# A change to a kernel

A Trainium2 kernel in Tile for eight cores. Each change is traced through the code before it is run; then its result is given, and at the end why.

## The inputs

From the reference program:

~~~python
kernel_name = 'mk_sandwich_d2_jaxref_r8_afba7b'
~~~

The reference program's inputs, by name, type and shape, before any split over the cores:

~~~text
L0_attn_embeddings: bfloat16 [16, 256, 128]
L0_attn_guidance_trajectories: bfloat16 [64, 128]
L0_ffn_gate_w: bfloat16 [8, 128]
L0_ffn_gate_b: bfloat16 [8]
L0_ffn_w1: bfloat16 [8, 512, 128]
L0_ffn_b1: bfloat16 [8, 512]
L0_ffn_w2: bfloat16 [8, 128, 512]
L0_ffn_b2: bfloat16 [8, 128]
L1_attn_w_q: bfloat16 [1024, 128]
L1_attn_w_kv: bfloat16 [128, 128]
L1_attn_w_out: bfloat16 [128, 1024]
L1_attn_ln_g: bfloat16 [128]
L1_attn_ln_b: bfloat16 [128]
L1_attn_lno_g: bfloat16 [128]
L1_attn_lno_b: bfloat16 [128]
L1_ffn_w1_w: bfloat16 [512, 128]
L1_ffn_w1_s: bfloat16 [512]
L1_ffn_w2_w: bfloat16 [512, 128]
L1_ffn_w2_s: bfloat16 [512]
L1_ffn_h1_w: bfloat16 [512, 512]
L1_ffn_h1_s: bfloat16 [512]
L1_ffn_h2_w: bfloat16 [512, 512]
L1_ffn_h2_s: bfloat16 [512]
L1_ffn_w3_w: bfloat16 [128, 512]
L1_ffn_w3_s: bfloat16 [128]
~~~

## The kernel

This version passes the check below. Parts that the changes do not touch are left out, as marked.

~~~python
import numpy as np
from concourse import mybir, bass
from concourse.replica_groups import CoreAddress, get_dma_mask_from_physical, logical_to_physical_core_id
F32 = mybir.dt.float32
BF = mybir.dt.bfloat16
U32 = mybir.dt.uint32
I32 = mybir.dt.int32
A = mybir.AluOpType
AF = mybir.ActivationFunctionType
AX = mybir.AxisListType.X
P = 128
EPS = 1e-5
LIMIT = 64.0 * 75.0 ** 2
def input_shard_spec():
    return {"L0_attn_embeddings": (("core_a", "core_b", "hbm"), None, None)}
def _band():
    S, W = 256, 8
    m = np.zeros((S, S), np.float32)
    for pos in range(1, S):
        w = min(pos, W)
        for k in range(W):
            idx = pos - W + k
            if idx < 0:
                continue
            j = k - (W - w)
            m[pos, idx] = np.float32(0.1) + np.float32(0.9) * np.float32(j) / np.float32(max(w - 1, 1)) if w > 1 else 0.1
    return m
def _consts():
    b = _band()
    return np.concatenate([b[0:P, 0:P].T, b[P:2 * P, 0:P].T, b[P:2 * P, P:2 * P].T], axis=1).astype(np.float32)
def _route(arm):
    base = arm.logical - arm.logical % 8
    root = logical_to_physical_core_id(base, arm.node_id_4)
    addr = CoreAddress.from_physical(root)
    masks = {r: get_dma_mask_from_physical(logical_to_physical_core_id(base + r, arm.node_id_4), root) for r in range(1, 8)}
    return addr.pnc, addr.rid, masks
def kernel(tc, ins, outs):
# ... lines 38 to 44 left out
    with ExitStack() as st:
        wp = st.enter_context(tc.sbuf_pool(name="wp", bufs=1))
        hpool = st.enter_context(tc.sbuf_pool(name="hpool", bufs=3))
        psh = [st.enter_context(tc.psum_pool(name=f"ps{h}", bufs=4)) for h in range(2)]
        def W(shape, name, dt=F32):
            return wp.tile(shape, dt, name=name)
        def PS(h, shape, name, dt=F32):
            return psh[h].tile(shape, dt, name=f"{name}_{h}", tag=f"one{h}")
# ... lines 53 to 66 left out
        epsb = W([P, 1], "epsb")
# ... lines 68 to 71 left out
        nc.vector.memset(ones_f[:], 1.0)
        def warm(n, h=0):
            wps = PS(h, [P, 512], "wps")
            for _ in range(n):
                tc.keep_in_program_order(nc.tensor.matmul(wps[:], lhsT=wrm[:, 0:P], rhs=wrm[:], start=True, stop=True))
# ... lines 77 to 85 left out
        idb = W([P, P], "idb", BF)
        nc.gpsimd.tensor_copy(out=idb[:], in_=IDt[:])
        ID = IDt[:]
# ... lines 89 to 98 left out
        def bcast(n, name):
            t = W([P, n], f"bc_{name}", BF)
            nc.gpsimd.dma_start(out=t[:], in_=ins[name][:].partition_broadcast(P))
            return t
        lnog, lnob = bcast(P, "L1_attn_lno_g"), bcast(P, "L1_attn_lno_b")
# ... lines 104 to 146 left out
        gt_ps = PS(0, [P, 64], "gt_ps")
        nc.tensor.transpose(out=gt_ps[:], in_=gh[:], identity=IDt[0:64, 0:64])
        ghT = W([P, 64], "ghT")
        nc.vector.tensor_copy(out=ghT[:], in_=gt_ps[:])
# ... lines 151 to 154 left out
        woC = W([P, 8, P], "woC", BF)
        fw1T = W([P, 512], "fw1T", BF)
        fw2T = W([P, 512], "fw2T", BF)
        fh1T = W([P, 4, 512], "fh1T", BF)
        fh2T = W([P, 4, 512], "fh2T", BF)
        fw3T = W([P, 4, P], "fw3T", BF)
        def gate_setup():
            gws = W([8, 1], "gws")
            nc.vector.reduce_sum(out=gws[:], in_=gw_b[:], axis=AX)
            gwc = W([8, P], "gwc")
            nc.vector.tensor_scalar(out=gws[:], in0=gws[:], scalar1=1.0 / P, scalar2=None, op0=A.mult)
            nc.vector.tensor_scalar(out=gwc[:], in0=gw_b[:], scalar1=gws[:, 0:1], scalar2=None, op0=A.subtract)
            gw_ps = PS(1, [P, 8], "gw_ps")
            nc.tensor.transpose(out=gw_ps[:], in_=gwc[:], identity=IDt[0:8, 0:8])
            nc.vector.tensor_copy(out=gwT[:], in_=gw_ps[:])
            mt_ps = PS(1, [P, 64], "mt_ps", BF)
            nc.tensor.transpose(out=mt_ps[:], in_=misc[:], identity=idb[0:64, 0:64])
            nc.vector.tensor_copy(out=mT[:], in_=mt_ps[:])
            nc.vector.memset(mcol[:, 0:1], 1.0 / P)
# ... lines 174 to 176 left out
        def mean_setup():
            mp = PS(0, [P, 12], "mp")
            for c in range(8):
                nc.tensor.matmul(mp[:, c:c + 1], lhsT=won[:, c * P:(c + 1) * P], rhs=mcol[:, 0:1], start=True, stop=True)
            for c in range(4):
                nc.tensor.matmul(mp[:, 8 + c:9 + c], lhsT=w3n[:, c * P:(c + 1) * P], rhs=mcol[:, 1:2], start=True, stop=True)
            nc.scalar.copy(out=wmean[:], in_=mp[:])
        def late_setup():
            for s in range(2):
                nc.gpsimd.tensor_copy(out=wkkT[:, 64 * s:64 * s + 64], in_=wkvT[:, 0, 0:64])
            nc.gpsimd.tensor_tensor(out=f3[:], in0=fw3R[:], in1=s3bc[:].unsqueeze(1).to_broadcast([P, 4, P]), op=A.mult)
            nc.gpsimd.tensor_tensor(out=fw1T[:], in0=fw1R[:, 0, :], in1=s1bc[:], op=A.mult)
            nc.gpsimd.tensor_tensor(out=fw2T[:], in0=fw2R[:, 0, :], in1=s2bc[:], op=A.mult)
            for wT, wR, sc in ((fh1T, fh1R, sh1bc), (fh2T, fh2R, sh2bc)):
                for c in range(4):
                    nc.gpsimd.tensor_tensor(out=wT[:, c, :], in0=wR[:, c, :], in1=sc[:], op=A.mult)
        def center_setup():
            nc.gpsimd.tensor_tensor(out=woC[:], in0=woT[:], in1=wmean[:, 0:8].unsqueeze(2).to_broadcast([P, 8, P]), op=A.subtract)
            nc.gpsimd.tensor_tensor(out=fw3T[:], in0=f3[:], in1=wmean[:, 8:12].unsqueeze(2).to_broadcast([P, 4, P]), op=A.subtract)
        nmax = W([1, 1], "nmax")
        kones = W([P, 1], "kones", BF)
        nc.vector.memset(kones[:], 1.0)
        def norm_setup():
            g2 = W([P, 2], "qg2")
            nc.gpsimd.tensor_tensor(out=g2[:], in0=mT[:, 32:34], in1=mT[:, 32:34], op=A.mult)
            g3 = W([P, 2], "qg3")
            nc.gpsimd.tensor_scalar(out=g3[:, 0:1], in0=g2[:, 0:1], scalar1=1.125, scalar2=None, op0=A.mult)
            nc.gpsimd.tensor_scalar(out=g3[:, 1:2], in0=g2[:, 1:2], scalar1=9.0, scalar2=None, op0=A.mult)
            wcol = W([P, 1], "wcol", BF)
            nc.gpsimd.tensor_tensor(out=wcol[:], in0=g3[:, 0:1], in1=g3[:, 1:2], op=A.add)
            sq = [wp.tile([P, 512], BF, name=f"wsq{k}", tag=f"TP0{k}01") for k in range(2)]
            for k in range(2):
                nc.gpsimd.tensor_tensor(out=sq[k][:], in0=wqT[:, 0, k * 512:(k + 1) * 512], in1=wqT[:, 0, k * 512:(k + 1) * 512], op=A.mult)
            G.update(wcol=wcol, wsq=sq)
        km = W([1, 2], "kmax")
        def query_mm():
            G["qn"] = qn = PS(1, [1, P], "qn")
            wcol, sq = G["wcol"], G["wsq"]
            for k in range(2):
                for j in range(8):
                    nc.tensor.matmul(qn[:, k * 64:(k + 1) * 64], lhsT=wcol[:], rhs=sq[k][:].rearrange("p (h j e) -> p j h e", h=8, j=8)[:, j], start=(j == 0), stop=(j == 7))
        def query_max():
            qh = W([1, 16], "qh")
            nc.vector.reduce_sum(out=qh[:], in_=G["qn"][:].rearrange("p (h e) -> p h e", e=8), axis=AX)
            nc.vector.reduce_max(out=nmax[:], in_=qh[:], axis=AX)
        def key_norm(h):
            kn = PS(0, [1, 256], f"kn{h}")
            nc.tensor.matmul(kn[:], lhsT=kones[:], rhs=H[h]["ks"][:], start=True, stop=True)
            nc.vector.reduce_max(out=km[:, h:h + 1], in_=kn[:], axis=AX)
        def check_norms():
            bd = W([1, 2], "bnd", I32)
            nc.gpsimd.tensor_scalar(out=bd[:], in0=km[:], scalar1=nmax[:, 0:1], scalar2=LIMIT, op0=A.mult, op1=A.is_le)
            safe = W([1, 1], "safe", I32)
            nc.gpsimd.tensor_tensor(out=safe[:], in0=bd[:, 0:1], in1=bd[:, 1:2], op=A.mult)
            return safe
        def exact_attention():
            with tc.For_i(0, 8, 1) as c:
                for h in range(2):
                    d = H[h]
                    kT, qT, v, aT = d["kT"], d["qT"], d["v"], d["aT"]
                    for t in range(2):
                        n = (t + 1) * P
                        qc = W([P, P], f"xq{t}{h}", BF)
                        nc.vector.tensor_copy(out=qc[:].unsqueeze(1), in_=qT[:, bass.ds(c, 1), t * P:(t + 1) * P])
                        sp = [PS(h, [P, 256], f"xsp{s}") for s in range(2)]
                        for s in range(2):
                            nc.tensor.matmul(sp[s][:, 0:n], lhsT=qc[64 * s:64 * s + 64, :], rhs=kT[64 * s:64 * s + 64, 0:n], start=True, stop=True)
                        sm = hpool.tile([P, 2, 256], F32, name="xsm", tag="hU")
                        for s in range(2):
                            nc.vector.tensor_copy(out=sm[:, s, 0:n], in_=sp[s][:, 0:n])
                        nc.gpsimd.affine_select(out=sm[:, :, t * P:n], in_=sm[:, :, t * P:n], pattern=[[0, 2], [-1, P]], compare_op=A.is_ge, fill=-3.0e38, base=0, channel_multiplier=1)
                        mx = W([P, 2], f"xmx{t}{h}")
                        nc.vector.reduce_max(out=mx[:], in_=sm[:, :, 0:n], axis=AX)
                        nb = W([P, 2], f"xnb{t}{h}")
                        nc.vector.tensor_scalar(out=nb[:], in0=mx[:], scalar1=-1.0 / 64, scalar2=None, op0=A.mult)
                        sum_ = W([P, 2], f"xsum{t}{h}")
                        E = wp.tile([P, 2, 256], BF, name=f"xE{t}{h}", tag=f"TP0{t}0{h}")
                        for s in range(2):
                            nc.scalar.activation(out=E[:, s, 0:n], in_=sm[:, s, 0:n], func=AF.Exp, scale=1.0 / 64, bias=nb[:, s:s + 1], accum_out=sum_[:, s:s + 1])
                        ep = PS(h, [P, 2, 2, P], "xep", BF)
                        for s in range(2):
                            for k in range(t + 1):
                                nc.tensor.transpose(out=ep[:, s, k, :], in_=E[:, s, k * P:(k + 1) * P], identity=idb[:])
                        eT = wp.tile([P, 2, 2, P], BF, name=f"xeT{t}{h}", tag=f"TP0{t}1{h}")
                        nc.vector.tensor_copy(out=eT[:, :, 0:t + 1, :], in_=ep[:, :, 0:t + 1, :])
                        av = PS(h, [P, 2, 64], "xav")
                        for s in range(2):
                            for k in range(t + 1):
                                nc.tensor.matmul(av[:, s, :], lhsT=eT[:, s, k, :], rhs=v[:, k, 0:64], start=(k == 0), stop=(k == t))
                        rc = W([P, 2], f"xrc{t}{h}")
                        nc.vector.reciprocal(out=rc[:], in_=sum_[:])
                        a = W([P, 2, 64], f"xa{t}{h}", BF)
                        nc.vector.tensor_tensor(out=a[:], in0=av[:], in1=rc[:].unsqueeze(2).to_broadcast([P, 2, 64]), op=A.mult)
                        ap = PS(h, [P, P], "xap", BF)
                        nc.tensor.transpose(out=ap[:], in_=a[:].rearrange("p s e -> p (s e)"), identity=idb[:])
                        nc.vector.tensor_copy(out=aT[:, bass.ds(c, 1), t * P:(t + 1) * P], in_=ap[:].unsqueeze(1))
        b1T = lambda e, c: mT[:, e * 4 + c:e * 4 + c + 1]
        lng, lnb = mT[:, 32:33], mT[:, 33:34]
        H = [dict() for _ in range(2)]
        G = dict()
        def stats(srcs, name):
            n = len(srcs)
            mv = W([P, n, 2], f"{name}_mv")
            for t, s in enumerate(srcs):
                bs = W([P, 6], f"{name}_bs{t}")
                nc.vector.bn_stats(out=bs[:], in_=s)
                nc.vector.bn_aggr(out=mv[:, t, :], in_=bs[:])
            return mv
        def rsqrt(src, name, n=2, scale=1.0, bias=None):
            tmp = W([P, n], f"{name}_l")
            dst = W([P, n], f"{name}_r")
            nc.scalar.activation(out=tmp[:], in_=src, func=AF.Ln, scale=scale, bias=(epsb if bias is None else bias)[:, 0:1])
            nc.scalar.activation(out=dst[:], in_=tmp[:], func=AF.Exp, scale=-0.5)
            return dst
        def rsqrt_pool(src, name, eng=nc.vector, n=2, scale=None, eps=EPS):
            tmp = W([P, n], f"{name}_l")
            dst = W([P, n], f"{name}_r")
            if scale is None:
                eng.tensor_scalar(out=tmp[:], in0=src, scalar1=eps, scalar2=None, op0=A.add)
            else:
                eng.tensor_scalar(out=tmp[:], in0=src, scalar1=scale, scalar2=eps, op0=A.mult, op1=A.add)
            nc.gpsimd.tensor_tensor(out=dst[:], in0=tmp[:], in1=mhalf[:, 0:n], op=A.pow)
            return dst
        def shift(mv, r, prev, name, n):
            t = W([P, n], f"{name}_t")
            nc.gpsimd.tensor_tensor(out=t[:], in0=mv, in1=r, op=A.mult)
            c = W([P, n], f"{name}_c")
            if prev is None:
                nc.gpsimd.tensor_scalar(out=c[:], in0=t[:], scalar1=-1.0, scalar2=None, op0=A.mult)
            else:
                nc.gpsimd.tensor_tensor(out=c[:], in0=prev, in1=t[:], op=A.subtract)
            return c
        R4 = range(4)
        def stageA():
            S = lambda shape, name, dt=F32: W(shape, f"A{name}", dt)
            mv = stats([x[:, t, :] for t in R4], "A1")
            r = rsqrt(mv[:, :, 1], "A1", 4)
            u = S([P, 4, P], "u")
            for t in R4:
                nc.vector.tensor_scalar(out=u[:, t, :], in0=x[:, t, :], scalar1=mv[:, t, 0:1], scalar2=r[:, t:t + 1], op0=A.subtract, op1=A.mult)
            dT = PS(1, [P, 4, P], "dT")
            df = PS(0, [P, 4, P], "df")
            for t in R4:
                last = t % 2 == 1
                nc.tensor.matmul(dT[:, t, :], lhsT=u[:, t, :], rhs=Dm[:], start=True, stop=last)
                if not last:
                    nc.tensor.matmul(dT[:, t, 127:128], lhsT=u[0:1, t + 1, :], rhs=Eb[:, 127:128], start=False, stop=True)
            for t in R4:
                last = t % 2 == 1
                nc.tensor.matmul(df[:, t, :], lhsT=Dm[:], rhs=u[:, t, :], start=True, stop=last)
                if not last:
                    nc.tensor.matmul(df[:, t, :], lhsT=Eb[:], rhs=u[0:1, t + 1, :], start=False, stop=True)
            dTs = S([P, 4, P], "dTs")
            nc.vector.tensor_copy(out=dTs[:, 0:2, :], in_=dT[:, 0:2, :])
            nc.scalar.copy(out=dTs[:, 2:4, :], in_=dT[:, 2:4, :])
            dots = PS(1, [P, 4, 64], "dots")
            for t in R4:
                nc.tensor.matmul(dots[:, t, :], lhsT=dTs[:, t, :], rhs=ghT[:], start=True, stop=True)
            warm(8, 1)
            m2 = S([P, 4], "m2")
            for t in R4:
                sq = S([P, P], f"sq{t}")
                nc.scalar.activation(out=sq[:], in_=df[:, t, :], func=AF.Square, accum_out=m2[:, t:t + 1])
            m2c = S([P, 4], "m2c")
            nc.vector.tensor_scalar(out=m2c[:], in0=m2[:], scalar1=1e-18, scalar2=None, op0=A.max)
            val = S([P, 4], "val")
            nc.vector.tensor_scalar(out=val[:], in0=m2[:], scalar1=1e-12, scalar2=None, op0=A.is_gt)
            lm = S([P, 4], "lm")
            nc.scalar.activation(out=lm[:], in_=m2c[:], func=AF.Ln)
            rn = S([P, 4], "rn")
            nc.scalar.activation(out=rn[:], in_=lm[:], func=AF.Exp, scale=-0.5)
            mx = S([P, 4], "mx")
            nc.vector.reduce_max(out=mx[:], in_=dots[:], axis=AX)
# ... lines 350 to 355 left out
            E = S([P, 4, 64], "E")
            se = S([P, 4], "se")
            for t in R4:
                nc.scalar.activation(out=E[:, t, :], in_=dots[:, t, :], func=AF.Exp, scale=sc[:, t:t + 1], bias=nb[:, t:t + 1])
            mag = S([P, 4], "mag")
            nc.scalar.activation(out=mag[:], in_=lm[:], func=AF.Exp, scale=0.5)
            e4 = S([P, 4], "e4")
            nc.scalar.activation(out=e4[:], in_=mag[:], func=AF.Exp, scale=-4.0)
            eT = PS(1, [64, 4, P], "eT")
            for t in R4:
                nc.tensor.transpose(out=eT[:, t, :], in_=E[:, t, :], identity=ID)
            warm(2)
            den = S([P, 4], "den")
# ... lines 369 to 373 left out
            R = S([P, 4, P + 1], "R")
# ... lines 375 to 419 left out
        def gate():
            S = lambda shape, name, dt=F32: W(shape, f"G{name}", dt)
# ... lines 422 to 484 left out
        def moe():
            S = lambda shape, name, dt=F32: W(shape, f"M{name}", dt)
            oh, xwT, ohb = G["oh"], G["xwT"], G["ohb"]
            acc = S([P, 4, P], "acc")
            def up(e):
                ht = hpool.tile([P, 4, 512], BF, name="hT")
                for c in R4:
                    hps = PS(c % 2, [P, 512], "hps")
                    o = (e % 2) * 512 + c * P
                    nc.tensor.matmul(hps[:], lhsT=w1T[e // 2][:, 0, o:o + P], rhs=xwT[:], start=True, stop=True)
                    if c < 3 or e % 2 == 1:
                        nc.scalar.activation(out=ht[:, c, :], in_=hps[:], func=AF.Relu, bias=b1T(e, c))
                    else:
                        nc.vector.tensor_scalar(out=ht[:, c, :], in0=hps[:], scalar1=b1T(e, c), scalar2=0.0, op0=A.add, op1=A.max)
                return ht
            def down(e, ht):
                for h in range(2):
                    yps = PS(h, [P, 2, P], "yps")
                    for k in range(2):
                        t = 2 * h + k
                        for c in R4:
                            nc.tensor.matmul(yps[:, k, :], lhsT=ht[:, c, t * P:(t + 1) * P], rhs=w2T[e // 2][:, c, (e % 2) * P:(e % 2 + 1) * P], start=(c == 0), stop=(c == 3))
                    for k in range(2):
                        t = 2 * h + k
                        nc.vector.scalar_tensor_tensor(out=acc[:, t, :], in0=yps[:, k, :], scalar=oh[:, t, e:e + 1], in1=acc[:, t, :], op0=A.mult, op1=A.add)
# ... lines 510 to 519 left out
            def up2(e, h):
                ht = hpool.tile([P, 4, 256], BF, name="hU")
# ... lines 522 to 533 left out
            def down2(e, h, ht):
                yps = PS(h, [P, 2, P], "yps")
                for k in range(2):
                    for c in R4:
                        nc.tensor.matmul(yps[:, k, :], lhsT=ht[:, c, k * P:(k + 1) * P], rhs=w2T[e // 2][:, c, (e % 2) * P:(e % 2 + 1) * P], start=(c == 0), stop=(c == 3))
                for k in range(2):
                    t = 2 * h + k
                    nc.vector.scalar_tensor_tensor(out=acc[:, t, :], in0=yps[:, k, :], scalar=oh[:, t, e:e + 1], in1=acc[:, t, :], op0=A.mult, op1=A.add)
            NJ = 5
# ... lines 543 to 551 left out
            def ln2_stats(h):
                mv = stats([acc[:, 2 * h + t, :] for t in range(2)], f"M2{h}")
                r = (rsqrt_pool if h else rsqrt)(mv[:, :, 1], f"M2{h}")
                H[h]["m2"] = (mv, r)
            def ln2_apply(h):
                mv, r = H[h]["m2"]
                for t in range(2):
                    nc.vector.scalar_tensor_tensor(out=x2[:, 2 * h + t, :], in0=acc[:, 2 * h + t, :], scalar=r[:, t:t + 1], in1=G["x1"][:, 2 * h + t, :], op0=A.mult, op1=A.add)
                c = shift(mv[:, :, 0], r[:], G["c"][h][:], f"M2{h}", 2)
                H[h].update(x=x2[:, 2 * h:2 * h + 2, :], c=c)
# ... lines 562 to 574 left out
        def ln3_stats(h):
            x2 = H[h]["x"]
            mv = stats([x2[:, t, :] for t in range(2)], f"T1{h}")
            if h:
                rr = rsqrt_pool(mv[:, :, 1], f"T1{h}", nc.gpsimd, scale=1.0 + EPS, eps=EPS * EPS)
            else:
                rr = rsqrt(mv[:, :, 1], f"T1{h}", scale=1.0 + EPS, bias=eps2b)
            H[h]["m3"] = (mv, rr)
        def TT(h):
            return lambda shape, name, dt=F32: W(shape, f"T{name}{h}", dt)
        def ln3_norm(h):
            d, S = H[h], TT(h)
            mv, rr = d["m3"]
            xn = S([P, 2, P], "xn", BF)
            for t in range(2):
                nc.vector.tensor_scalar(out=xn[:, t, :], in0=d["x"][:, t, :], scalar1=mv[:, t, 0:1], scalar2=rr[:, t:t + 1], op0=A.subtract, op1=A.mult)
            d["xn"] = xn
        def ln3_tr(h):
            d, S = H[h], TT(h)
            xn = d["xn"]
            xp = PS(1, [P, 2 * P], f"xp3{h}", BF)
            for t in range(2):
                nc.tensor.transpose(out=xp[:, t * P:(t + 1) * P], in_=xn[:, t, :], identity=idb[:])
            xT = S([P, 2 * P], "xT", BF)
            nc.vector.tensor_scalar(out=xT[:], in0=xp[:], scalar1=lng, scalar2=lnb, op0=A.mult, op1=A.add)
            d["xT"] = xT
        def k_proj(h):
            d, S = H[h], TT(h)
            kp = PS(1, [P, 2 * P], f"kp{h}")
            nc.tensor.matmul(kp[:], lhsT=wkkT[:], rhs=d["xT"][:], start=True, stop=True)
# ... lines 605 to 612 left out
            d["P0"] = [[wp.tile([P, 2, 256], BF, name=f"TP0{g}{s}{h}", tag=f"TP0{g}{s}{h}") for s in range(2)] for g in range(4)]
# ... lines 614 to 617 left out
        def q_mm(h, g):
            d = H[h]
            qp = PS(0 if h and g > 1 else 1, [P, 2, 256], f"qp{h}")
            for k in range(2):
                c = 2 * g + k
                nc.tensor.matmul(qp[:, k, :], lhsT=wqT[:, 0, c * P:(c + 1) * P], rhs=d["xT"][:], start=True, stop=True)
            d["qp"][g] = qp
        def q_cp(h, g):
            d = H[h]
            nc.vector.tensor_copy(out=d["qT"][:, 2 * g:2 * g + 2, :], in_=d["qp"][g][:])
        def v_mm(h):
            d = H[h]
            d["vp"] = PS(1 - h, [P, 2, 64], f"vp{h}")
            for t in range(2):
                nc.tensor.matmul(d["vp"][:, t, :], lhsT=d["xT"][:, t * P:(t + 1) * P], rhs=wkvT[:, 0, 64:128], start=True, stop=True)
        def v_cp(h):
            d = H[h]
            v = TT(h)([P, 2, 65], "v", BF)
            nc.gpsimd.memset(v[:, :, 64:65], 1.0)
            nc.vector.tensor_copy(out=v[:, :, 0:64], in_=d["vp"][:])
            d["v"] = v
        def s_mm(h, g):
            d = H[h]
            kT, qT = d["kT"], d["qT"]
            sps = [PS(h, [P, 2, 256], f"sp{s}") for s in range(2)]
            for k in range(2):
                for s in range(2):
                    nc.tensor.matmul(sps[s][:, k, :], lhsT=kT[64 * s:64 * s + 64, 0:P], rhs=qT[64 * s:64 * s + 64, 2 * g + k, :], start=True, stop=True)
            for s in range(2):
                p = d["P0"][g][s]
                nc.scalar.activation(out=p[:], in_=sps[s][:], func=AF.Exp, scale=1.0 / 64)
                nc.gpsimd.affine_select(out=p[:, :, 0:P], in_=p[:, :, 0:P], pattern=[[0, 2], [1, P]], compare_op=A.is_ge, fill=0.0, base=0, channel_multiplier=-1)
        def s_mm1(h, gg):
            d = H[h]
            kT, qT = d["kT"], d["qT"]
            sps = [PS(h, [P, 4, P], f"sq{s}") for s in range(2)]
            for k in range(4):
                for s in range(2):
                    nc.tensor.matmul(sps[s][:, k, :], lhsT=kT[64 * s:64 * s + 64, P:2 * P], rhs=qT[64 * s:64 * s + 64, 4 * gg + k, P:2 * P], start=True, stop=True)
            for s in range(2):
                p = d["P1"][gg][s]
                nc.scalar.activation(out=p[:], in_=sps[s][:], func=AF.Exp, scale=1.0 / 64)
                nc.gpsimd.affine_select(out=p[:], in_=p[:], pattern=[[0, 4], [1, P]], compare_op=A.is_ge, fill=0.0, base=0, channel_multiplier=-1)
        CH = ((0, 6), (6, 6), (12, 4))
        def av_mm(h, t, j):
            d = H[h]
            lo, n = CH[j]
            v, P0, P1 = d["v"], d["P0"], d["P1"]
            av = PS(h, [P, n, 65], "av")
            for i in range(n):
                c, s = (lo + i) // 2, (lo + i) % 2
                nc.tensor.matmul(av[:, i, :], lhsT=P0[c // 2][s][:, c % 2, t * P:(t + 1) * P], rhs=v[:, 0, :], start=True, stop=(t == 0))
                if t == 1:
                    nc.tensor.matmul(av[:, i, :], lhsT=P1[c // 4][s][:, c % 4, :], rhs=v[:, 1, :], start=False, stop=True)
            d["av"][t, j] = av
        def av_nm(h, t, j):
            d = H[h]
            lo, n = CH[j]
            av, rc, a = d["av"][t, j], d["rc"][t], d["a"][t]
            nc.vector.reciprocal(out=rc[:, lo:lo + n], in_=av[:, :, 64])
            nc.vector.tensor_tensor(out=a[:, lo:lo + n, :], in0=av[:, :, 0:64], in1=rc[:, lo:lo + n].unsqueeze(2).to_broadcast([P, n, 64]), op=A.mult)
        def a_tr(h, t):
            d = H[h]
            a, aT = d["a"][t], d["aT"]
            split = h == 1 and t == 1
            aps = PS(h, [P, 4 if split else 8, P], "aps", BF)
            apt = PS(h, [P, 4, P], "apt", BF) if split else aps[:, 4:8, :]
            for c in range(8):
                nc.tensor.transpose(out=aps[:, c, :] if c < 4 else apt[:, c - 4, :], in_=a[:, 2 * c:2 * c + 2, :], identity=idb[:])
            if h == 0 and t == 0:
                nc.vector.tensor_copy(out=aT[:, :, 0:P], in_=aps[:])
            elif not split:
                nc.scalar.copy(out=aT[:, :, t * P:(t + 1) * P], in_=aps[:])
            else:
                nc.scalar.copy(out=aT[:, 0:4, P:2 * P], in_=aps[:, 0:4, :])
                nc.vector.tensor_copy(out=aT[:, 4:8, P:2 * P], in_=apt[:])
        def fill(n, h):
            wps = PS(h, [P, 512], "wps")
            for _ in range(n):
                nc.tensor.matmul(wps[:], lhsT=wrm[:, 0:P], rhs=wrm[:], start=True, stop=True)
        def attention():
            ln3_tr(0)
            fill(1, 0)
            k_proj(0)
            G["ln2_stats"](1)
# ... lines 703 to 705 left out
            G["ln2_apply"](1)
            fill(1, 0)
            s_mm(0, 0)
            q_cp(0, 1)
# ... lines 710 to 716 left out
            q_mm(0, 3)
            s_mm1(0, 0)
            q_cp(0, 3)
            query_max()
# ... lines 721 to 726 left out
            q_cp(1, 0)
            s_mm1(0, 1)
            q_mm(1, 1)
            q_cp(1, 1)
# ... lines 731 to 737 left out
            v_cp(1)
            av_mm(0, 0, 0)
            av_nm(0, 0, 0)
            s_mm1(1, 0)
            for j in (1, 2):
                av_mm(0, 0, j)
                av_nm(0, 0, j)
            s_mm(1, 2)
            key_norm(0)
            key_norm(1)
            s_mm(1, 3)
            a_tr(0, 0)
            for j in range(3):
                av_mm(0, 1, j)
                av_nm(0, 1, j)
            s_mm1(1, 1)
            G["safe"] = check_norms()
            a_tr(0, 1)
            for j in range(3):
                av_mm(1, 0, j)
                av_nm(1, 0, j)
            av_mm(1, 1, 0)
            out_proj(0)
            av_mm(1, 1, 1)
            a_tr(1, 0)
            av_mm(1, 1, 2)
            for j in range(3):
                av_nm(1, 1, j)
            a_tr(1, 1)
            out_scale(0)
        def out_proj(h, again=""):
            d = H[h]
            S = lambda shape, name, dt=F32: W(shape, f"T{name}{h}{again}", dt)
            aT = d["aT"]
            opj = PS(h, [P, 2, P], "opj")
            for t in range(2):
                for c in range(8):
                    nc.tensor.matmul(opj[:, t, :], lhsT=aT[:, c, t * P:(t + 1) * P], rhs=woC[:, c, :], start=(c == 0), stop=(c == 7))
            ss = S([P, 2], "ss")
            if not again:
                d["jk"] = [S([P, P], f"jk{t}", BF) for t in range(2)]
                d["z2"] = S([P, 2, P], "z2")
            for t in range(2):
                nc.scalar.activation(out=d["jk"][t][:], in_=opj[:, t, :], func=AF.Square, accum_out=ss[:, t:t + 1])
            d["r2"] = rsqrt(ss[:], f"T2{h}{again}", scale=1.0 / P)
            d["opj"] = opj
        def out_scale(h):
            d = H[h]
            opj, r = d["opj"], d["r2"]
            for t in range(2):
                nc.vector.scalar_tensor_tensor(out=d["z2"][:, t, :], in0=opj[:, t, :], scalar=r[:, t:t + 1], in1=lnog[:], op0=A.mult, op1=A.mult)
        def attn_tail(h):
            d = H[h]
            S = lambda shape, name, dt=F32: W(shape, f"T{name}{h}", dt)
            x2 = d["x"]
            z2 = d["z2"]
            z3 = S([P, 2, P], "z3")
            nc.vector.tensor_tensor(out=z3[:], in0=z2[:], in1=lnob[:].unsqueeze(1).to_broadcast([P, 2, P]), op=A.add)
            mv = stats([z3[:, t, :] for t in range(2)], f"T3{h}")
            r = (rsqrt_pool if h else rsqrt)(mv[:, :, 1], f"T3{h}")
            x3 = S([P, 2, P], "x3")
            for t in range(2):
                nc.vector.scalar_tensor_tensor(out=x3[:, t, :], in0=z3[:, t, :], scalar=r[:, t:t + 1], in1=x2[:, t, :], op0=A.mult, op1=A.add)
            mv2 = stats([x3[:, t, :] for t in range(2)], f"F1{h}")
            r2 = (rsqrt_pool if h else rsqrt)(mv2[:, :, 1], f"F1{h}")
            if h == 0:
                pin = S([P, 2], "pin")
                tc.keep_in_program_order(nc.scalar.activation(out=pin[:], in_=H[1]["r2"][:], func=AF.Gelu))
            if h == 1:
                warm(12)
            xn = S([P, 2, P], "xn4", BF)
            for t in range(2):
                nc.vector.tensor_scalar(out=xn[:, t, :], in0=x3[:, t, :], scalar1=mv2[:, t, 0:1], scalar2=r2[:, t:t + 1], op0=A.subtract, op1=A.mult)
            c = shift(mv[:, :, 0], r[:], d["c"][:], f"T3{h}", 2)
            x3s = S([P, 2, P], "x3s")
            nc.gpsimd.tensor_tensor(out=x3s[:], in0=x3[:], in1=c[:].unsqueeze(2).to_broadcast([P, 2, P]), op=A.add)
            d.update(x=x3s, xn4=xn)
        def ffn_a(h):
            d = H[h]
            S = lambda shape, name, dt=F32: W(shape, f"F{name}{h}", dt)
            xn = d["xn4"]
            xp = PS(h, [P, 2 * P], "xp4", BF)
            for t in range(2):
                nc.tensor.transpose(out=xp[:, t * P:(t + 1) * P], in_=xn[:, t, :], identity=idb[:])
            xT = S([P, 2 * P], "xT", BF)
            if h:
                tc.keep_in_program_order(nc.scalar.copy(out=xT[:], in_=xp[:]))
            else:
                nc.vector.tensor_copy(out=xT[:], in_=xp[:])
            h0 = S([P, 4, 256], "h0", BF)
            for b in range(2):
                pa = PS(h, [P, 2, 256], "ffa")
                pb = PS(h, [P, 2, 256], "ffb")
                th = wp.tile([P, 2, 256], BF, name=f"Fth{b}{h}", tag=f"TP00{b}{h}")
                ga = wp.tile([P, 2, 256], BF, name=f"Fga{b}{h}", tag=f"TP01{b}{h}")
                gb = wp.tile([P, 2, 256], BF, name=f"Fgb{b}{h}", tag=f"TP02{b}{h}")
                for k in range(2):
                    c = 2 * b + k
                    nc.tensor.matmul(pa[:, k, :], lhsT=fw1T[:, c * P:(c + 1) * P], rhs=xT[:], start=True, stop=True)
                for k in range(2):
                    c = 2 * b + k
                    nc.tensor.matmul(pb[:, k, :], lhsT=fw2T[:, c * P:(c + 1) * P], rhs=xT[:], start=True, stop=True)
                if b == 1:
                    if h == 0:
                        warm(6, 1)
                tanh = nc.scalar.activation(out=th[:], in_=pa[:], func=AF.Tanh, scale=0.5)
                if h == 0:
                    tc.keep_in_program_order(tanh)
                half = nc.scalar.activation(out=gb[:], in_=pb[:], func=AF.Copy, scale=0.5)
                if h == 0:
                    tc.keep_in_program_order(half)
                nc.vector.scalar_tensor_tensor(out=ga[:], in0=th[:], scalar=1.0, in1=pa[:], op0=A.add, op1=A.mult)
                nc.vector.tensor_tensor(out=h0[:, 2 * b:2 * b + 2, :], in0=ga[:], in1=gb[:], op=A.mult)
            d["h0"] = h0
        def ffn_h(h, src, wT, nm):
            d = H[h]
            S = lambda shape, name, dt=F32: W(shape, f"F{name}{h}", dt)
            cur = d[src]
            nx = S([P, 4, 256], nm, BF)
            for b in range(2):
                hps = PS(h, [P, 2, 256], "ff" + nm)
                for k in range(2):
                    o = 2 * b + k
                    for c in range(4):
                        nc.tensor.matmul(hps[:, k, :], lhsT=wT[:, c, o * P:(o + 1) * P], rhs=cur[:, c, :], start=(c == 0), stop=(c == 3))
                nc.scalar.activation(out=nx[:, 2 * b:2 * b + 2, :], in_=hps[:], func=AF.Gelu)
            d[nm] = nx
        def ffn_c(h):
            d = H[h]
            S = lambda shape, name, dt=F32: W(shape, f"F{name}{h}", dt)
            cur = d["h2"]
            yp = PS(h, [P, 2, P], "ffy")
            for t in range(2):
                for c in range(4):
                    nc.tensor.matmul(yp[:, t, :], lhsT=cur[:, c, t * P:(t + 1) * P], rhs=fw3T[:, c, :], start=(c == 0), stop=(c == 3))
            ss = S([P, 2], "ss")
            for t in range(2):
                junk = S([P, P], f"jk{t}", BF)
                nc.scalar.activation(out=junk[:], in_=yp[:, t, :], func=AF.Square, scale=P ** -0.5, accum_out=ss[:, t:t + 1])
            r = rsqrt_pool(ss[:], f"F2{h}", nc.gpsimd)
            xo = W([P, 2, P], f"xo{h}", BF)
            for t in range(2):
                nc.vector.scalar_tensor_tensor(out=xo[:, t, :], in0=yp[:, t, :], scalar=r[:, t:t + 1], in1=d["x"][:, t, :], op0=A.mult, op1=A.add)
            d["xo"] = xo
        ev = [W([P, 8, 2 * P], f"ev{h}", BF) for h in range(2)]
        for h in range(2):
            nc.gpsimd.memset(ev[h][:], 0.0)
        def send(h, cc):
            recv = cc.sems[h]
            xo = H[h]["xo"]
            xof = xo[:].rearrange("p t d -> p (t d)")
            for arm in tc.SwitchCoreId([mybir.EngineType.Pool], n=128):
                pid, rid, masks = _route(arm)
                r = arm.logical % 8
                if r:
                    cc.remote_dma(ev[h][:, r, :], xof, remote_sem=recv, pid=pid, routing_id=rid, dma_engine_mask=masks[r])
                else:
                    if h == 0:
                        cc.wait_entry_barrier(synchronizes=[])
                    cc.wait_inc(recv, sum(m.bit_count() for m in masks.values()), acquire=[ev[h][:]])
        def store(h):
            xo = H[h]["xo"]
            o4 = out.rearrange("(r h) (t p) d -> h p r t d", h=2, p=P)
            nc.scalar.dma_start(out=o4[h, :, 0, :, :], in_=xo[:])
            for t in range(2):
                nc.sync.dma_start(out=o4[h, :, 1:8, t, :], in_=ev[h][:, 1:8, t * P:(t + 1) * P])
        stageA()
        gate_setup()
        gate()
        late_setup()
        moe()
        with tc.manual_schedule(engines={mybir.EngineType.PE, mybir.EngineType.DVE, mybir.EngineType.Activation, mybir.EngineType.Pool}):
            attention()
        ok = nc.values_load(G["safe"][:], min_val=0, max_val=1)
        with tc.If(ok == 0):
            exact_attention()
            out_proj(0, "x")
            out_scale(0)
        out_proj(1)
        out_scale(1)
        attn_tail(0)
        attn_tail(1)
        with tc.collective(replica_groups=[list(range(8))], shared_outs=[ev[0][:], ev[1][:]], sems=2) as cc:
            ffn_a(0)
            ffn_a(1)
            ffn_h(0, "h0", fh1T, "h1")
            ffn_h(0, "h1", fh2T, "h2")
            ffn_h(1, "h0", fh1T, "h1")
            ffn_c(0)
            send(0, cc)
            ffn_h(1, "h1", fh2T, "h2")
            ffn_c(1)
            send(1, cc)
        store(0)
        store(1)
~~~

## The check

Each version is built for the chip and then run in the instruction-level simulator with its race detector on. The run must end, and the outputs must be finite and agree with the reference within bounds. A version can fail by a data race, a semaphore race, a deadlock, NaN or inf, wrong values, a read of memory that it has not written, or a refusal by the build. The simulator fills memory that was never written with NaN and refuses most reads of bytes that still belong to an earlier tile. Tile gives a tile its slot at its first write; tiles of one tag take their slots in the order in which the code first writes them, while other ready work may be reordered; a deadlock over slots is found when the kernel is built.

## Change 1, to the kernel above

~~~diff
--- before.py
+++ after.py
@@ -747,15 +747,18 @@
             key_norm(1)
             s_mm(1, 3)
             a_tr(0, 0)
+            s_mm1(1, 1)
             for j in range(3):
                 av_mm(0, 1, j)
                 av_nm(0, 1, j)
-            s_mm1(1, 1)
             G["safe"] = check_norms()
+            av_mm(1, 0, 0)
+            av_nm(1, 0, 0)
+            av_mm(1, 0, 1)
             a_tr(0, 1)
-            for j in range(3):
-                av_mm(1, 0, j)
-                av_nm(1, 0, j)
+            av_nm(1, 0, 1)
+            av_mm(1, 0, 2)
+            av_nm(1, 0, 2)
             av_mm(1, 1, 0)
             out_proj(0)
             av_mm(1, 1, 1)
@@ -764,112 +767,109 @@
             for j in range(3):
                 av_nm(1, 1, j)
             a_tr(1, 1)
-            out_scale(0)
-        def out_proj(h, again=""):
-            d = H[h]
-            S = lambda shape, name, dt=F32: W(shape, f"T{name}{h}{again}", dt)
+            fill(3, 0)
+        def out_proj(h, again=False):
+            d, S = H[h], TT(h)
             aT = d["aT"]
-            opj = PS(h, [P, 2, P], "opj")
+            if not again:
+                d["opj"] = PS(h, [P, 2, P], "opj")
+                d["ss"] = S([P, 2], "ss")
+                d["jk"] = [S([P, P], f"jk{t}", BF) for t in range(2)]
+                d["z2"] = S([P, 2, P], "z2")
+                d["lt"] = S([P, 2], "lt")
+                d["r2"] = S([P, 2], "r2")
+            opj, ss = d["opj"], d["ss"]
             for t in range(2):
                 for c in range(8):
                     nc.tensor.matmul(opj[:, t, :], lhsT=aT[:, c, t * P:(t + 1) * P], rhs=woC[:, c, :], start=(c == 0), stop=(c == 7))
-            ss = S([P, 2], "ss")
-            if not again:
-                d["jk"] = [S([P, P], f"jk{t}", BF) for t in range(2)]
-                d["z2"] = S([P, 2, P], "z2")
             for t in range(2):
                 nc.scalar.activation(out=d["jk"][t][:], in_=opj[:, t, :], func=AF.Square, accum_out=ss[:, t:t + 1])
-            d["r2"] = rsqrt(ss[:], f"T2{h}{again}", scale=1.0 / P)
-            d["opj"] = opj
+            nc.scalar.activation(out=d["lt"][:], in_=ss[:], func=AF.Ln, scale=1.0 / P, bias=epsb[:, 0:1])
+            nc.scalar.activation(out=d["r2"][:], in_=d["lt"][:], func=AF.Exp, scale=-0.5)
         def out_scale(h):
             d = H[h]
-            opj, r = d["opj"], d["r2"]
-            for t in range(2):
-                nc.vector.scalar_tensor_tensor(out=d["z2"][:, t, :], in0=opj[:, t, :], scalar=r[:, t:t + 1], in1=lnog[:], op0=A.mult, op1=A.mult)
-        def attn_tail(h):
-            d = H[h]
-            S = lambda shape, name, dt=F32: W(shape, f"T{name}{h}", dt)
-            x2 = d["x"]
-            z2 = d["z2"]
-            z3 = S([P, 2, P], "z3")
-            nc.vector.tensor_tensor(out=z3[:], in0=z2[:], in1=lnob[:].unsqueeze(1).to_broadcast([P, 2, P]), op=A.add)
-            mv = stats([z3[:, t, :] for t in range(2)], f"T3{h}")
-            r = (rsqrt_pool if h else rsqrt)(mv[:, :, 1], f"T3{h}")
-            x3 = S([P, 2, P], "x3")
-            for t in range(2):
-                nc.vector.scalar_tensor_tensor(out=x3[:, t, :], in0=z3[:, t, :], scalar=r[:, t:t + 1], in1=x2[:, t, :], op0=A.mult, op1=A.add)
-            mv2 = stats([x3[:, t, :] for t in range(2)], f"F1{h}")
-            r2 = (rsqrt_pool if h else rsqrt)(mv2[:, :, 1], f"F1{h}")
-            if h == 0:
-                pin = S([P, 2], "pin")
-                tc.keep_in_program_order(nc.scalar.activation(out=pin[:], in_=H[1]["r2"][:], func=AF.Gelu))
-            if h == 1:
-                warm(12)
-            xn = S([P, 2, P], "xn4", BF)
-            for t in range(2):
-                nc.vector.tensor_scalar(out=xn[:, t, :], in0=x3[:, t, :], scalar1=mv2[:, t, 0:1], scalar2=r2[:, t:t + 1], op0=A.subtract, op1=A.mult)
+            for t in range(2):
+                nc.vector.scalar_tensor_tensor(out=d["z2"][:, t, :], in0=d["opj"][:, t, :], scalar=d["r2"][:, t:t + 1], in1=lnog[:], op0=A.mult, op1=A.mult)
+        def out_bias(h):
+            d = H[h]
+            d["z3"] = TT(h)([P, 2, P], "z3")
+            nc.vector.tensor_tensor(out=d["z3"][:], in0=d["z2"][:], in1=lnob[:].unsqueeze(1).to_broadcast([P, 2, P]), op=A.add)
+        def ln4_stats(h):
+            d = H[h]
+            mv = stats([d["z3"][:, t, :] for t in range(2)], f"T3{h}")
+            d["m4"] = (mv, (rsqrt_pool if h else rsqrt)(mv[:, :, 1], f"T3{h}"))
+        def ln4_apply(h):
+            d = H[h]
+            d["x3"] = TT(h)([P, 2, P], "x3")
+            r = d["m4"][1]
+            for t in range(2):
+                nc.vector.scalar_tensor_tensor(out=d["x3"][:, t, :], in0=d["z3"][:, t, :], scalar=r[:, t:t + 1], in1=d["x"][:, t, :], op0=A.mult, op1=A.add)
+        def ln5_stats(h):
+            d = H[h]
+            mv = stats([d["x3"][:, t, :] for t in range(2)], f"F1{h}")
+            d["m5"] = (mv, (rsqrt_pool if h else rsqrt)(mv[:, :, 1], f"F1{h}"))
+        def ln5_apply(h):
+            d = H[h]
+            mv, r = d["m5"]
+            d["xn4"] = TT(h)([P, 2, P], "xn4", BF)
+            for t in range(2):
+                nc.vector.tensor_scalar(out=d["xn4"][:, t, :], in0=d["x3"][:, t, :], scalar1=mv[:, t, 0:1], scalar2=r[:, t:t + 1], op0=A.subtract, op1=A.mult)
+        def ln4_shift(h):
+            d, S = H[h], TT(h)
+            mv, r = d["m4"]
             c = shift(mv[:, :, 0], r[:], d["c"][:], f"T3{h}", 2)
-            x3s = S([P, 2, P], "x3s")
-            nc.gpsimd.tensor_tensor(out=x3s[:], in0=x3[:], in1=c[:].unsqueeze(2).to_broadcast([P, 2, P]), op=A.add)
-            d.update(x=x3s, xn4=xn)
-        def ffn_a(h):
-            d = H[h]
-            S = lambda shape, name, dt=F32: W(shape, f"F{name}{h}", dt)
-            xn = d["xn4"]
+            d["xr"] = S([P, 2, P], "x3s")
+            nc.gpsimd.tensor_tensor(out=d["xr"][:], in0=d["x3"][:], in1=c[:].unsqueeze(2).to_broadcast([P, 2, P]), op=A.add)
+        def FF(h):
+            return lambda shape, name, dt=F32: W(shape, f"F{name}{h}", dt)
+        def ffn_tr(h):
+            d, S = H[h], FF(h)
             xp = PS(h, [P, 2 * P], "xp4", BF)
             for t in range(2):
-                nc.tensor.transpose(out=xp[:, t * P:(t + 1) * P], in_=xn[:, t, :], identity=idb[:])
-            xT = S([P, 2 * P], "xT", BF)
-            if h:
-                tc.keep_in_program_order(nc.scalar.copy(out=xT[:], in_=xp[:]))
-            else:
-                nc.vector.tensor_copy(out=xT[:], in_=xp[:])
-            h0 = S([P, 4, 256], "h0", BF)
-            for b in range(2):
-                pa = PS(h, [P, 2, 256], "ffa")
-                pb = PS(h, [P, 2, 256], "ffb")
-                th = wp.tile([P, 2, 256], BF, name=f"Fth{b}{h}", tag=f"TP00{b}{h}")
-                ga = wp.tile([P, 2, 256], BF, name=f"Fga{b}{h}", tag=f"TP01{b}{h}")
-                gb = wp.tile([P, 2, 256], BF, name=f"Fgb{b}{h}", tag=f"TP02{b}{h}")
+                nc.tensor.transpose(out=xp[:, t * P:(t + 1) * P], in_=d["xn4"][:, t, :], identity=idb[:])
+            d["fT"] = S([P, 2 * P], "xT", BF)
+            nc.scalar.copy(out=d["fT"][:], in_=xp[:])
+            d["h0"] = S([P, 4, 256], "h0", BF)
+            d["g"] = dict()
+        def ffn_up(h, b):
+            d = H[h]
+            pa = PS(h, [P, 2, 256], "ffa")
+            pb = PS(h, [P, 2, 256], "ffb")
+            for wT, ps in ((fw1T, pa), (fw2T, pb)):
                 for k in range(2):
                     c = 2 * b + k
-                    nc.tensor.matmul(pa[:, k, :], lhsT=fw1T[:, c * P:(c + 1) * P], rhs=xT[:], start=True, stop=True)
-                for k in range(2):
-                    c = 2 * b + k
-                    nc.tensor.matmul(pb[:, k, :], lhsT=fw2T[:, c * P:(c + 1) * P], rhs=xT[:], start=True, stop=True)
-                if b == 1:
-                    if h == 0:
-                        warm(6, 1)
-                tanh = nc.scalar.activation(out=th[:], in_=pa[:], func=AF.Tanh, scale=0.5)
-                if h == 0:
-                    tc.keep_in_program_order(tanh)
-                half = nc.scalar.activation(out=gb[:], in_=pb[:], func=AF.Copy, scale=0.5)
-                if h == 0:
-                    tc.keep_in_program_order(half)
-                nc.vector.scalar_tensor_tensor(out=ga[:], in0=th[:], scalar=1.0, in1=pa[:], op0=A.add, op1=A.mult)
-                nc.vector.tensor_tensor(out=h0[:, 2 * b:2 * b + 2, :], in0=ga[:], in1=gb[:], op=A.mult)
-            d["h0"] = h0
-        def ffn_h(h, src, wT, nm):
-            d = H[h]
-            S = lambda shape, name, dt=F32: W(shape, f"F{name}{h}", dt)
+                    nc.tensor.matmul(ps[:, k, :], lhsT=wT[:, c * P:(c + 1) * P], rhs=d["fT"][:], start=True, stop=True)
+            th = wp.tile([P, 2, 256], BF, name=f"Fth{b}{h}", tag=f"TP00{b}{h}")
+            gb = wp.tile([P, 2, 256], BF, name=f"Fgb{b}{h}", tag=f"TP02{b}{h}")
+            nc.scalar.activation(out=th[:], in_=pa[:], func=AF.Tanh, scale=0.5)
+            nc.scalar.activation(out=gb[:], in_=pb[:], func=AF.Copy, scale=0.5)
+            d["g"][b] = (pa, th, gb)
+        def ffn_glu(h, b):
+            d = H[h]
+            pa, th, gb = d["g"][b]
+            ga = wp.tile([P, 2, 256], BF, name=f"Fga{b}{h}", tag=f"TP01{b}{h}")
+            nc.vector.scalar_tensor_tensor(out=ga[:], in0=th[:], scalar=1.0, in1=pa[:], op0=A.add, op1=A.mult)
+            nc.vector.tensor_tensor(out=d["h0"][:, 2 * b:2 * b + 2, :], in0=ga[:], in1=gb[:], op=A.mult)
+        def ffn_h(h, src, wT, nm, b):
+            d = H[h]
             cur = d[src]
-            nx = S([P, 4, 256], nm, BF)
-            for b in range(2):
-                hps = PS(h, [P, 2, 256], "ff" + nm)
-                for k in range(2):
-                    o = 2 * b + k
-                    for c in range(4):
-                        nc.tensor.matmul(hps[:, k, :], lhsT=wT[:, c, o * P:(o + 1) * P], rhs=cur[:, c, :], start=(c == 0), stop=(c == 3))
-                nc.scalar.activation(out=nx[:, 2 * b:2 * b + 2, :], in_=hps[:], func=AF.Gelu)
-            d[nm] = nx
-        def ffn_c(h):
-            d = H[h]
-            S = lambda shape, name, dt=F32: W(shape, f"F{name}{h}", dt)
-            cur = d["h2"]
-            yp = PS(h, [P, 2, P], "ffy")
-            for t in range(2):
+            if b == 0:
+                d[nm] = FF(h)([P, 4, 256], nm, BF)
+            hps = PS(h, [P, 2, 256], "ff" + nm)
+            for k in range(2):
+                o = 2 * b + k
                 for c in range(4):
-                    nc.tensor.matmul(yp[:, t, :], lhsT=cur[:, c, t * P:(t + 1) * P], rhs=fw3T[:, c, :], start=(c == 0), stop=(c == 3))
+                    nc.tensor.matmul(hps[:, k, :], lhsT=wT[:, c, o * P:(o + 1) * P], rhs=cur[:, c, :], start=(c == 0), stop=(c == 3))
+            nc.scalar.activation(out=d[nm][:, 2 * b:2 * b + 2, :], in_=hps[:], func=AF.Gelu)
+        def ffn_y(h):
+            d = H[h]
+            d["yp"] = PS(h, [P, 2, P], "ffy")
+            for t in range(2):
+                for c in range(4):
+                    nc.tensor.matmul(d["yp"][:, t, :], lhsT=d["h2"][:, c, t * P:(t + 1) * P], rhs=fw3T[:, c, :], start=(c == 0), stop=(c == 3))
+        def ffn_out(h):
+            d, S = H[h], FF(h)
+            yp = d["yp"]
             ss = S([P, 2], "ss")
             for t in range(2):
                 junk = S([P, P], f"jk{t}", BF)
@@ -877,7 +877,7 @@
             r = rsqrt_pool(ss[:], f"F2{h}", nc.gpsimd)
             xo = W([P, 2, P], f"xo{h}", BF)
             for t in range(2):
-                nc.vector.scalar_tensor_tensor(out=xo[:, t, :], in0=yp[:, t, :], scalar=r[:, t:t + 1], in1=d["x"][:, t, :], op0=A.mult, op1=A.add)
+                nc.vector.scalar_tensor_tensor(out=xo[:, t, :], in0=yp[:, t, :], scalar=r[:, t:t + 1], in1=d["xr"][:, t, :], op0=A.mult, op1=A.add)
             d["xo"] = xo
         ev = [W([P, 8, 2 * P], f"ev{h}", BF) for h in range(2)]
         for h in range(2):
@@ -911,22 +911,54 @@
         ok = nc.values_load(G["safe"][:], min_val=0, max_val=1)
         with tc.If(ok == 0):
             exact_attention()
-            out_proj(0, "x")
+            out_proj(0, True)
+        M3 = {mybir.EngineType.PE, mybir.EngineType.DVE, mybir.EngineType.Activation}
+        with tc.manual_schedule(engines=M3 | {mybir.EngineType.Pool}):
             out_scale(0)
-        out_proj(1)
-        out_scale(1)
-        attn_tail(0)
-        attn_tail(1)
+            out_proj(1)
+            fill(4, 0)
+            out_bias(0)
+            ln4_stats(0)
+            out_scale(1)
+            ln4_apply(0)
+            out_bias(1)
+            ln4_stats(1)
+            ln5_stats(0)
+            ln4_shift(0)
+            pin = W([P, 2], "pin")
+            nc.scalar.activation(out=pin[:], in_=H[0]["m5"][1][:], func=AF.Gelu)
+            ln4_apply(1)
+            ln5_apply(0)
+            ffn_tr(0)
+            fill(2, 0)
+            ln5_stats(1)
+            ln4_shift(1)
+            ffn_up(0, 0)
+            ffn_up(0, 1)
+            ln5_apply(1)
+            ffn_tr(1)
         with tc.collective(replica_groups=[list(range(8))], shared_outs=[ev[0][:], ev[1][:]], sems=2) as cc:
-            ffn_a(0)
-            ffn_a(1)
-            ffn_h(0, "h0", fh1T, "h1")
-            ffn_h(0, "h1", fh2T, "h2")
-            ffn_h(1, "h0", fh1T, "h1")
-            ffn_c(0)
+            with tc.manual_schedule(engines=M3):
+                ffn_glu(0, 0)
+                ffn_up(1, 0)
+                ffn_glu(0, 1)
+                ffn_up(1, 1)
+                for b in range(2):
+                    ffn_h(0, "h0", fh1T, "h1", b)
+                for b in range(2):
+                    ffn_glu(1, b)
+                for b in range(2):
+                    ffn_h(1, "h0", fh1T, "h1", b)
+                for b in range(2):
+                    ffn_h(0, "h1", fh2T, "h2", b)
+                ffn_h(1, "h1", fh2T, "h2", 0)
+                ffn_y(0)
+                ffn_h(1, "h1", fh2T, "h2", 1)
+                ffn_out(0)
             send(0, cc)
-            ffn_h(1, "h1", fh2T, "h2")
-            ffn_c(1)
+            with tc.manual_schedule(engines=M3):
+                ffn_y(1)
+                ffn_out(1)
             send(1, cc)
         store(0)
         store(1)
~~~

### Trace

1. The diff, in order.
   - `attention()` moves `s_mm1(1, 1)` ahead of the `av_mm(0, 1, j)` loop, places `a_tr(0, 1)` among the `av_mm(1, 0, j)` calls, drops `out_scale(0)` and adds `fill(3, 0)`. Tags `one0` and `one1`.
   - `out_proj` takes a boolean. The first call makes `opj`, `ss`, `jk`, `z2`, `lt` and `r2`; the second call rewrites them.
   - `attn_tail` becomes `out_bias`, `ln4_*` and `ln5_*`, with `xr` in place of the overwritten `x`.
   - `ffn_a` becomes `ffn_tr`, `ffn_up` and `ffn_glu`; `ffn_h` gains `b`; `ffn_c` becomes `ffn_y` and `ffn_out`.
   - The driver gets a second manual block, and two more inside the collective over PE, DVE and Activation.
   - Partly left out: attention, gate, gate_setup, k_proj, moe, stageA, up2.

2. `s_mm1(1, 1)` moved up. Are its operands ready? It reads `qT[.., 4..7, P:2P]`, that is groups 2 and 3 of `q_cp`. `s_mm(1, 2)` and `s_mm(1, 3)` stand before it and read the same groups. Could `P1[1][1]` sit in a slot that `av_mm(0, 1, j)` must still read? The `P1` lines are left out. `s_mm1(1, 0)` already stands before those readers, so at least `P1[1][0]` does not wait for them; no printed line shows that gg = 1 is tagged otherwise.

3. Bank slots there. `one1`: `s_mm(1, 3)` holds two `sp` tiles and `s_mm1(1, 1)` two more, four of four. Each is freed by an Exp on Activation, issued in the same order, and none waits on later PE work. On Pool the affine selects then precede `check_norms`, whose inputs `km` and `nmax` come from earlier code. Nothing waits backwards.

4. Attention tail on `one1`, in first-write order: av(1,0,0), av(1,0,1), av(1,0,2), av(1,1,0), av(1,1,1), aps(1,0), av(1,1,2), then aps and apt of (1,1). The three av(1,0,j) are freed by `av_nm(1, 0, j)`, all printed before `av_mm(1, 1, 0)`. At av(1,1,2) the live tiles are av(1,1,0), av(1,1,1), aps(1,0) and itself: four. The next aps needs one freed; `av_nm(1, 1, j)` on DVE precedes `a_tr(1, 1)`. On `one0`: three av(0,1,j) freed by `av_nm`, aps(0,1) freed by its scalar copy, then `opj`, then `wps`. It fits.

5. Does `a_tr(0, 1)` read `a` complete? All three `av_nm(0, 1, j)` precede it. `a_tr(1, 0)` still follows `av_nm(1, 0, 2)`, and `out_proj(0)` follows both `a_tr(0, t)`.

6. `opj` of half 0 now lives from attention through the `If` until `out_scale(0)`. Does `exact_attention` still find slots? Tag `one0` has 4, one held, 3 left. For h = 0, t = 0, c = 0: sp0, sp1, then ep is the third. av needs sp0 freed, which happens after the DVE copy into `sm`, a predecessor of E and so of ep. ap takes sp1's slot. The t = 1 trip's sp tiles take freed ep and av slots; trip c = 7 is the same. The peak demand of three is met.

7. The second call, `out_proj(0, True)`, rewrites `opj`. Does it add to the old sum? The first matmul for each t has `start=(c == 0)`; the Trainium skill's PSUM page says such a matmul clears the bank's bits and overwrites. Clearing during t = 1 touches the t = 0 bits, but that group has finished and its data stays. `ss` is written through `accum_out`: could it add to the old 8 bytes? The earlier code handed it a fresh tile, which the simulator fills with NaN, and that result was finite, so the output replaces. `lt` and `r2` are overwritten. When `ok` is 1 the block is skipped and the attention values stand; `out_scale(0)` afterwards reads whichever is there. `z2` is thus written once, after either path, and before `out_bias(0)`.

8. Second manual block, engine by engine.
   - DVE: scale(0), bias(0), T30 stats, scale(1), apply4(0), bias(1), T31 stats with the add, F10 stats, apply4(1), apply5(0), F11 stats with the add, apply5(1).
   - Activation: Square twice, Ln, Exp for half 1; Ln, Exp for T30; the same for F10; Gelu into `pin`; copy `fT`; tanh and halving twice; copy `fT` for half 1.
   - Pool: pow T31, shift 0, pow F11, shift 1.
   
   Scale(1) waits for Exp of half 1, which needs only PE. T30's Ln waits for T30 stats, ahead of scale(1) on DVE. Apply4(1) waits for pow T31, which waits for a DVE op earlier on the queue. Shift 0 needs `x3` of half 0. Apply5(1) needs pow F11, with only shift 0 before it on Pool. No cycle.

9. PE in that block: out_proj(1), then xp of half 1, in `one1`; wps, xp, wps, pa, pb, pa, pb in `one0`. `opj` of half 0 is freed by scale(0). pb tiles are freed by the Copy on Activation, xp by the `fT` copy. Even all of pa00, pb00, pa01, pb01 at once make four. The two pa tiles stay live into the collective until `ffn_glu`.

10. Collective, PE order: up(1,0), up(1,1) in `one1`, after xp of half 1: pa, pb, pa, pb, with xp freed by Activation. Then h1 of half 0 in `one0`: two slots besides the two pa, and `ffn_glu(0, b)` is ahead on DVE. Glu(0,1) does not wait for up(1,1). h1 of half 1 needs `h0`, from `ffn_glu(1, b)`, printed before it. `ffn_y(0)` follows both halves of `ffn_h(0, "h1", ...)`; `ffn_y(1)` follows both of half 1. `d[nm]` is made at b = 0 and fully written by b = 1.

11. Names and tags. `th`, `ga` and `gb` keep tags `TP00bh`, `TP01bh`, `TP02bh`; their earlier `P0` and `xE`/`xeT` holders were last read in attention or the `If`. `TT` gives `TxT0`, `FF` gives `FxT0`; `Tjk00` and `Fjk00` differ too. `x` is no longer replaced, and `ln4_apply` reads x2 under `x` while `ffn_out` reads `xr`, written by `ln4_shift` in the earlier block. `d["c"]` keeps its old writer.

12. Could DVE and Activation meet in one bank? `pa` is read by tanh, then by `ffn_glu`, which depends on `th`. `opj` is read by Square, then by scale through `r2`. `yp` likewise, through `r`. All ordered by data.

13. Sends. `send(0)` follows `ffn_out(0)`, which writes `xo`. Core 0's Pool waits for peers' first sends, and those need none of core 0's later work beyond the entry barrier. `ffn_out(1)`'s pow sits on Pool after that wait; peers' first sends do not depend on it. Semaphore counts are untouched.

14. Weighing. No step ends in a failure. The riskiest new access is the `opj` tile held across the `If` and rewritten inside; `start=(c == 0)` and the three remaining slots of `one0` close it. What remains is how the builder takes manual blocks next to live PSUM tiles and unseen `P1` tags. The forecast is a pass.

Verdict before the run: it passes the check (chance of passing: 77 in 100).

### Result

The version deadlocked.

~~~text
concourse.bass_interp.DeadlockException: Deadlock detected!
Tile xsp0_0_1491 (needed by I-1477, BassTileLoopBlock from kernel.py::233) is waiting for a slot of tag 'one0' of pool 'ps0' (bufs=4); only 1 of that tag's slots is held (by opj_0_1380), but this control-flow block can't start until as many are free as its body uses.
If the tiles on a line above must be live at the same time, raise bufs= for their tag or give some of them another tag.
Core 0 deadlocked waiting for tile slot xsp0_0_1491 (space=PSUM, bytes=262144, tag=Some("one0_ps0_101")) in instruction I-1477
Core 0, ins I-1637, InstMatmult from kernel.py::784 deadlocked waiting for instruction I-1523, InstTensorCopy from kernel.py::272 to complete in instruction I-1637
Core 0, ins I-1638, InstMatmult from kernel.py::784 deadlocked waiting for instruction I-1523, InstTensorCopy from kernel.py::272 to complete in instruction I-1638
Core 0, ins I-1638, InstMatmult from kernel.py::784 deadlocked waiting for instruction I-1637, InstMatmult from kernel.py::784 to start in instruction I-1638
Core 0, ins I-1639, InstMatmult from kernel.py::784 deadlocked waiting for instruction I-1638, InstMatmult from kernel.py::784 to start in instruction I-1639
Core 0, i
~~~

## Trying a fix

`xsp0_0_1491` waits for tag `one0` although only `opj_0_1380` holds one of its four slots. The block at line 233, `tc.For_i`, starts only when as many slots are free as its body uses; three do not suffice, so it needs all four. Change 1 dropped `out_scale(0)` from `attention()`, so its later call, the last reader of `opj`, stands behind the loop and the rewrite inside the `If`. Matmuls I-1637 and I-1638 at line 784, in `out_proj`, wait for the `aT` copy I-1523 at line 272, inside the stuck loop. The message is cut after I-1639. One cure: the first `opj` is released before the `If`, and the fallback gets its own `opj` and scaling. Scaling both times into the shared `z2` gives this without another buffer. No other printed PSUM tile spans the loop.

~~~diff
--- before.py
+++ after.py
@@ -768,10 +768,11 @@
                 av_nm(1, 1, j)
             a_tr(1, 1)
+            out_scale(0)
             fill(3, 0)
         def out_proj(h, again=False):
             d, S = H[h], TT(h)
             aT = d["aT"]
+            d["opj"] = PS(h, [P, 2, P], "opj")
             if not again:
-                d["opj"] = PS(h, [P, 2, P], "opj")
                 d["ss"] = S([P, 2], "ss")
                 d["jk"] = [S([P, P], f"jk{t}", BF) for t in range(2)]
@@ -913,7 +914,7 @@
             exact_attention()
             out_proj(0, True)
+            out_scale(0)
         M3 = {mybir.EngineType.PE, mybir.EngineType.DVE, mybir.EngineType.Activation}
         with tc.manual_schedule(engines=M3 | {mybir.EngineType.Pool}):
-            out_scale(0)
             out_proj(1)
             fill(4, 0)
~~~

The first `opj` ends with `out_scale(0)` before the loop, and `wps` ends with its matmuls, so all four `one0` slots can be free. The fallback's `opj` starts after the loop and ends inside the `If`; either path leaves `z2` complete. The remaining risk is a fault that the deadlock hid in the second manual block or the collective, where two `pa` tiles cross the boundary. Their slot counts fit four, so a pass is likelier. Chance of passing: 82 in 100.

The patched version passed the check.

The run confirms that with `opj` released before the `If` the version builds and passes; it was not run on a chip. The patch cures the fault. It gives up one `out_scale(0)` after the `If` for both paths, and the single `opj` that both calls shared. No printed line shows that the check's inputs take the fallback arm.

## Why change 1 failed

The case turns on how a dynamic loop gets PSUM slots. By the message, it must find as many free as its body uses before it starts, so it does not help that the body, recycling its slots, could live with three. For h = 0 the body first-writes ten tiles on `one0`, five in each of two `t` trips, against bufs=4. They share the four slots, and the loop needs all four free.

In the passing kernel `out_scale(0)` closed `attention()`, and `out_proj(0, "x")` made its own `opj` inside the `If`. No `one0` tile was held when the loop began.

On a chip. The build stops while the instructions are being ordered, so no program exists and nothing reaches a chip.

The trace in hindsight. Step 6 went wrong: "Tag `one0` has 4, one held, 3 left", closed with "The peak demand of three is met." It let tiles inside the loop recycle slots one by one and assumed that only simultaneous liveness counts. The printed code showed the parts: a `tc.For_i` body on `one0`, and a tile of that tag whose reader `out_scale(0)` stands after the enclosing `tc.If`. Step 14 named exactly this tile as the riskiest access, then closed it with the same count.

Step 13 has a further false statement: "Core 0's Pool waits for peers' first sends". `cc.wait_inc` by default executes nothing and holds no engine; core 0's later accesses to `ev[h]`, listed in `acquire=`, wait for the count. So the step's next claim, that the pow of `ffn_out(1)` "sits on Pool after that wait", is false too. Its conclusion that the peers' first sends do not depend on that pow stands.

Step 1 says that the second call of `out_proj` rewrites all six tiles; it does not write `z2`, which only `out_scale` writes, as step 7 has it. Step 8 says that only shift 0 stands before pow F11 on Pool; its own list puts pow T31 there as well, and its conclusion of no cycle is unaffected.

Step 7's reading of the rewrite of `opj` is left untested, since the patched version makes a fresh `opj` in each call. It still rewrites `ss`, `lt` and `r2`, though no printed line shows that the check's inputs take that arm.

To carry over. When a change keeps a pool tile that the loop body does not use live across a dynamic loop or the `If` around it, and no tile of that tag that the body uses holds a slot yet, count the slots of that tag that the whole loop body uses, at most `bufs=` of them, not the smallest number it could live with, and require them free beside the held tile before the loop starts.
